# A change to a kernel

A Trainium2 kernel in Tile for eight cores. Each change is traced through the code before it is run; then its result is given, and at the end why.

## The inputs

From the reference program:

~~~python
kernel_name = 'mk_adj_resnorm_d2_adj_r2_90cfc2'
~~~

The reference program's inputs, by name, type and shape, before any split over the cores:

~~~text
x: bfloat16 [4096, 128]
adj: bfloat16 [4096, 4096]
L0_gnn_x2: bfloat16 [4096, 128]
L0_gnn_eps1: bfloat16 [1]
L0_gnn_eps2: bfloat16 [1]
L0_gnn_W1: bfloat16 [3, 128, 128]
L0_gnn_b1: bfloat16 [3, 128]
L0_gnn_W2: bfloat16 [3, 128, 128]
L0_gnn_b2: bfloat16 [3, 128]
L0_gnn_Wm: bfloat16 [128, 256]
L0_gnn_bm: bfloat16 [128]
L1_gnn_gcn_w: bfloat16 [128, 128]
L1_gnn_gcn_b: bfloat16 [128]
L1_gnn_ln_g: bfloat16 [128]
L1_gnn_ln_b: bfloat16 [128]
L1_gnn_w_in: bfloat16 [128, 512]
L1_gnn_conv_w: bfloat16 [256, 4]
L1_gnn_conv_b: bfloat16 [256]
L1_gnn_w_xp: bfloat16 [256, 40]
L1_gnn_w_dt: bfloat16 [8, 256]
L1_gnn_b_dt: bfloat16 [256]
L1_gnn_A_log: bfloat16 [256, 16]
L1_gnn_D_skip: bfloat16 [256]
L1_gnn_w_out: bfloat16 [256, 128]
~~~

## The kernel

This version passes the check below.

~~~python
from contextlib import ExitStack
import concourse.bass as bass
from concourse import mybir
from concourse.libnrt import ArmIdentity
from concourse.masks import make_identity
from concourse.replica_groups import get_dma_mask_from_physical
BF = mybir.dt.bfloat16
F32 = mybir.dt.float32
AF = mybir.ActivationFunctionType
ALU = mybir.AluOpType
GROUP = [list(range(8))]
N = 4096
KB = 32
NS = 2
W = 259
OD, EV = 2, 131
EPS = 1e-5
ARMS = {}
for _k in range(512):
    _a = ArmIdentity(_k, n=512)
    ARMS[(_a.node_id_4, _a.logical)] = _a.pa
def to_first(arm):
    rank = arm.logical % 8
    cores = [ARMS[(arm.node_id_4, arm.logical - rank + r)] for r in range(8)]
    return rank, cores[0], [get_dma_mask_from_physical(c.phys, cores[0].phys) for c in cores]
def input_shard_spec():
    return {}
def kernel(tc, ins, outs):
    nc = tc.nc
    out = outs[0]
    pid_s = nc.sync.partition_id()
    pid_v = nc.vector.partition_id()
    ET = mybir.EngineType
    with (
        tc.tile_pool(name="cst", bufs=1) as cst,
        tc.tile_pool(name="big", bufs=1) as big,
        tc.tile_pool(name="wk", bufs=2) as wk,
        tc.tile_pool(name="ps", bufs=1, space=bass.MemoryType.PSUM) as ps,
        ExitStack() as late,
        tc.manual_schedule(engines={ET.PE, ET.Activation, ET.DVE, ET.Pool, ET.SP}),
    ):
        early = ExitStack()
        st1 = early.enter_context(tc.tile_pool(name="st1", bufs=1))
        ps1 = early.enter_context(tc.tile_pool(name="ps1", bufs=1, space=bass.MemoryType.PSUM))
        def mm(o, l, r, st=True, sp=True):
            nc.tensor.matmul(o, l, r, start=st, stop=sp)
        nc.scalar.preload_act_table_set("natural_log_exp_and_others")
        adj = ins["adj"]
        adj_v = adj[:, :].rearrange("(b p two) k -> b two p k", p=128, two=2)
        adj_n = [st1.tile([128, N], BF, name="adjn", bufs=4) for _ in range(2 * NS)]
        def load_adj(i, pieces, which=None):
            w = N // pieces
            for c in which or range(pieces):
                nc.sync.dma_start(
                    out=adj_n[i][:, c * w:(c + 1) * w],
                    in_=adj_v[bass.ds(pid_s + (i // 2) * 8, 1), i % 2, :, c * w:(c + 1) * w].rearrange("u p k -> (u p) k"),
                )
        xk = st1.tile([128, 16, 2, 128], BF, name="xk")
        x2k = st1.tile([128, 16, 2, 128], BF, name="x2k")
        halo = st1.tile([6, N], BF, name="halo")
        def load_x(t, name):
            v = ins[name][:, :].rearrange("(b p two) f -> p b two f", p=128, two=2)
            for c in range(4):
                nc.sync.dma_start(out=t[:, 4 * c:4 * c + 4], in_=v[:, 4 * c:4 * c + 4])
        load_adj(0, 4)
        wrap = nc.sync.snap((pid_s * 256 + (N - 3)) % N)
        nc.sync.dma_start(out=halo[0:3, :], in_=adj[bass.ds(wrap, 3), :])
        nc.sync.dma_start(out=halo[3:6, :], in_=adj[bass.ds(pid_s * 256 + 2045, 3), :])
        load_x(xk, "x")
        load_adj(1, 4)
        load_x(x2k, "L0_gnn_x2")
        load_adj(2, 4, (0, 1))
        w_nat = cst.tile([128, 8, 128], BF, name="w_nat")
        for t, name in enumerate(("L0_gnn_W1", "L0_gnn_W2")):
            nc.sync.dma_start(out=w_nat[:, 3 * t:3 * t + 3, :], in_=ins[name][:, :, :].rearrange("l o f -> o l f"))
        nc.sync.dma_start(out=w_nat[:, 6:8, :], in_=ins["L0_gnn_Wm"][:, :].rearrange("o (t f) -> o t f", t=2))
        load_adj(2, 4, (2, 3))
        load_adj(3, 2)
        ident = cst.tile([128, 128], BF, name="ident")
        make_identity(nc, ident[:])
        gd = nc.gpsimd.dma_start
        bcol_b = cst.tile([128, 9], BF, name="bcol_b")
        for t, name in enumerate(("L0_gnn_eps1", "L0_gnn_eps2")):
            gd(out=bcol_b[:, 6 + t:7 + t], in_=ins[name][:].rearrange("(u o) -> u o", u=1).to_broadcast([128, 1]))
        for t, name in enumerate(("L0_gnn_b1", "L0_gnn_b2")):
            gd(out=bcol_b[:, 3 * t:3 * t + 3], in_=ins[name][:, :].rearrange("l o -> o l"))
        bm_b = cst.tile([128, 128], BF, name="bm_b")
        gd(out=bm_b[:], in_=ins["L0_gnn_bm"][:].rearrange("(u o) -> u o", u=1).to_broadcast([128, 128]))
        gd(out=bcol_b[:, 8:9], in_=ins["L1_gnn_gcn_b"][:].rearrange("(p o) -> p o", o=1))
        OFF_CB, OFF_DT = 0, 256
        brow = cst.tile([128, 512], BF, name="brow")
        nc.vector.memset(brow[:], 0.0)
        junk0 = ps.tile([128, 512], F32, name="junk0", tag="c", bufs=2)
        for _ in range(8):
            mm(junk0[:], brow[:, 0:128], brow[:])
        w_xp = cst.tile([128, 2, 40], BF, name="w_xp")
        gd(out=w_xp[:], in_=ins["L1_gnn_w_xp"][:, :].rearrange("(a p) k -> p a k", p=128))
        w_in = cst.tile([128, 512], BF, name="w_in")
        gd(out=w_in[:], in_=ins["L1_gnn_w_in"][:, :])
        cw_b = cst.tile([128, 2, 4], BF, name="cw_b")
        w_dt = cst.tile([8, 256], BF, name="w_dt")
        alog_b = cst.tile([128, 4], BF, name="alog_b")
        gcn_w = cst.tile([128, 128], BF, name="gcn_w")
        lng_b = cst.tile([128, 2], BF, name="lng_b")
        dsk_b = cst.tile([128, 2], BF, name="dsk_b")
        w_out = cst.tile([128, 2, 128], BF, name="w_out")
        nc.sync.dma_start(out=cw_b[:], in_=ins["L1_gnn_conv_w"][:, :].rearrange("(a p) k -> p a k", p=128))
        nc.sync.dma_start(out=w_dt[:], in_=ins["L1_gnn_w_dt"][:, :])
        alog_v = ins["L1_gnn_A_log"][:, :].rearrange("(a c h d) n -> c (d n) a h", a=2, c=8, h=2)
        for a in range(2):
            nc.sync.dma_start(out=alog_b[:, 2 * a:2 * a + 2], in_=alog_v[bass.ds(pid_s, 1), :, a, :].rearrange("u p h -> (u p) h"))
        for o, name in ((OFF_CB, "L1_gnn_conv_b"), (OFF_DT, "L1_gnn_b_dt")):
            nc.sync.dma_start(out=brow[0:1, o:o + 256], in_=ins[name][:].rearrange("(u o) -> u o", u=1))
        nc.sync.dma_start(out=gcn_w[:], in_=ins["L1_gnn_gcn_w"][:, :])
        for t, name in enumerate(("L1_gnn_ln_g", "L1_gnn_ln_b")):
            nc.sync.dma_start(out=lng_b[:, t:t + 1], in_=ins[name][:].rearrange("(p o) -> p o", o=1))
        nc.sync.dma_start(out=dsk_b[:], in_=ins["L1_gnn_D_skip"][:].rearrange("(a p) -> p a", p=128))
        nc.sync.dma_start(out=w_out[:], in_=ins["L1_gnn_w_out"][:, :].rearrange("(a p) o -> p a o", p=128))
        ones = cst.tile([128, 256], BF, name="ones")
        nc.vector.memset(ones[:], 1.0)
        mean_m = cst.tile([128, 128], BF, name="mean_m")
        nc.vector.memset(mean_m[:], 1.0 / 128)
        eighth = cst.tile([128, 128], BF, name="eighth")
        nc.vector.memset(eighth[:], 0.125)
        epsc = cst.tile([128, 1], F32, name="epsc")
        nc.vector.memset(epsc[:], EPS)
        c40 = cst.tile([128, 1], F32, name="c40")
        nc.vector.memset(c40[:], 40.0)
        hmask = cst.tile([128, 8], F32, name="hmask")
        nc.vector.memset(hmask[:], 1.0)
        nc.vector.memset(hmask[:, 0:1], 0.0)
        SW = 4 + NS * 1024
        states = [cst.tile([128, SW], BF, name=f"state{q}") for q in range(4)]
        for q in range(4):
            nc.gpsimd.memset(states[q][:], 0.0)
        CW, BW = 516, 4098
        cb = cst.tile([128, 6 * CW + NS * BW], BF, name="cb")
        BO = [2 * CW, 4 * CW + BW]
        SL = [0, CW, 2 * CW + BW, 3 * CW + BW, 4 * CW + 2 * BW, 5 * CW + 2 * BW]
        CO = [[SL[i] for i in o] for o in ((1, 0, 2, 3), (4, 5, 3, 2))]
        bs = [cb[:, o:o + 2048].rearrange("p (r e m) -> p r e m", r=8, e=2) for o in BO]
        cs = [cb[:, o + 2048:o + 4096].rearrange("p (e r m) -> p e r m", e=2, r=8) for o in BO]
        for o in SL:
            nc.vector.memset(cb[:, o:o + 1], 0.0)
            nc.vector.memset(cb[:, o + 513:o + 514], 0.0)
        for j in range(NS):
            nc.vector.memset(cb[:, BO[j] + 4096:BO[j] + BW], 0.0)
        xs_dt = [cst.tile([128, 8, 128], BF, name=f"xsdt{j}") for j in range(NS)]
        for t in xs_dt:
            nc.vector.memset(t[64:128].rearrange("p r m -> p (r m)"), 0.0)
        xs_du = [cst.tile([32, 8, 256], BF, name=f"xsdu{j}") for j in range(NS)]
        hm = cst.tile([128, 1], F32, name="hm")
        cen_m = cst.tile([128, 128], BF, name="cen_m")
        w_t = cst.tile([128, 8, 128], BF, name="w_t")
        bcol = cst.tile([128, 9], F32, name="bcol")
        xb = cst.tile([128, NS, 2, 128], BF, name="xb")
        def setup_l0():
            nc.vector.tensor_copy(hm[:], hmask[:, bass.ds(pid_v, 1)])
            nc.vector.tensor_tensor(cen_m[:], ident[:], mean_m[:], ALU.subtract)
            pt = ps.tile([128, 8, 128], BF, name="pt", tag="c", bufs=2)
            for i in range(8):
                nc.tensor.transpose(pt[:, i, :], w_nat[:, i, :], ident[:])
            nc.scalar.copy(w_t[:], pt[:])
        def setup_cols():
            nc.vector.tensor_copy(bcol[:], bcol_b[:])
            nc.vector.tensor_scalar(bcol[:, 6:8], bcol[:, 6:8], 2.0, None, ALU.add)
        def setup_res():
            for j in range(NS):
                nc.vector.tensor_tensor(
                    xb[:, j], xk[:, bass.ds(pid_v + 8 * j, 1)].rearrange("p u two f -> p (u two) f"),
                    bm_b[:].unsqueeze(1).to_broadcast([128, 2, 128]), ALU.add)
        e0 = cst.tile([128, 4, 128], BF, name="e0")
        e1 = cst.tile([128, 4, 128], BF, name="e1")
        es = cst.tile([128, 4, 128], BF, name="es")
        sel8 = cst.tile([8, 128], BF, name="sel8")
        rsel = cst.tile([128, 2, 4, 128], BF, name="rsel")
        a_sc = cst.tile([128, 4], F32, name="a_sc")
        mrow = cst.tile([128, W], BF, name="mrow")
        nc.vector.memset(mrow[:], 0.0)
        lnb_m = cst.tile([128, W], BF, name="lnb_m")
        lng = cst.tile([128, 2], F32, name="lng")
        dsk = cst.tile([128, 2], F32, name="dsk")
        cw = cst.tile([128, 2, 4], F32, name="cw")
        diag = cst.tile([128, 4, 2, 128], BF, name="diag")
        w_k = cst.tile([128, 4, 2, 128], BF, name="w_k")
        xdt_t = cst.tile([8, 2, 128], BF, name="xdt_t")
        w_c = cst.tile([128, 2, 256], BF, name="w_c")
        w_bc = cst.tile([128, 2, 2, 128], BF, name="w_bc")
        def setup_bc():
            for t in range(2):
                for a in range(2):
                    nc.gpsimd.tensor_copy(
                        w_bc[:, a, t, :].rearrange("p (d n) -> p d n", n=16),
                        w_xp[:, a, 8 + 16 * t:24 + 16 * t].unsqueeze(1).to_broadcast([128, 8, 16]),
                    )
        def setup_sel():
            for t, e in ((0, e0), (1, e1)):
                nc.gpsimd.tensor_copy(
                    e[:].rearrange("p (a h) (d n) -> p a (h d) n", a=2, n=16),
                    ident[:, 0:64].rearrange("p (a e c) -> p e a c", a=2, e=2)[:, t].unsqueeze(3).to_broadcast([128, 2, 16, 16]),
                )
            nc.gpsimd.tensor_add(es[:], e0[:], e1[:])
            nc.gpsimd.tensor_copy(
                sel8[:].rearrange("p (d n) -> p d n", n=16), ident[0:8, 0:8].unsqueeze(2).to_broadcast([8, 8, 16]))
        def setup_diag():
            nc.gpsimd.tensor_copy(cw[:], cw_b[:])
            for k in range(4):
                for a in range(2):
                    nc.gpsimd.tensor_scalar(diag[:, k, a, :], ident[:], cw[:, a, k:k + 1], 0.0, ALU.mult, ALU.add)
        def setup_wk(k):
            pk = ps.tile([128, 2, 128], F32, name="pk", tag="c", bufs=2)
            for a in range(2):
                mm(pk[:, a, :], ones[:, 0:128], diag[:, k, a, :])
            nc.vector.tensor_tensor(w_k[:, k, :, :], pk[:], w_in[:, 0:256].rearrange("p (a c) -> p a c", a=2), ALU.mult)
        def setup_wc1():
            pt = ps.tile([8, 2, 128], BF, name="pt8", tag="c", bufs=2)
            for a in range(2):
                nc.tensor.transpose(pt[:, a, :], w_xp[:, a, 0:8], ident[:])
            nc.vector.tensor_copy(xdt_t[:], pt[:])
        def setup_wc2():
            pk = ps.tile([128, 2, 256], F32, name="pk2", tag="c", bufs=2)
            for a in range(2):
                mm(pk[:, a, :], xdt_t[:, a, :], w_dt[:])
            nc.vector.tensor_copy(w_c[:], pk[:])
        def setup_rsel(t):
            pt = ps.tile([128, 4, 128], BF, name="pt", tag="c", bufs=2)
            for q in range(4):
                nc.tensor.transpose(pt[:, q, :], (e0, e1)[t][:, q, :], ident[:])
            nc.vector.tensor_copy(rsel[:, t, :, :], pt[:])
        w_outc = cst.tile([128, 2, 128], BF, name="w_outc")
        def setup_out():
            for a in range(2):
                st = wk.tile([128, 6], F32, name="st")
                nc.vector.bn_stats(st[:], w_out[:, a, :])
                mv = wk.tile([128, 1, 2], F32, name="mv")
                nc.vector.bn_aggr(mv[:, 0, :], st[:])
                nc.vector.tensor_scalar(w_outc[:, a, :], w_out[:, a, :], mv[:, 0, 0:1], None, ALU.subtract)
        def setup_a():
            nc.scalar.activation(a_sc[:], alog_b[:], AF.Exp)
            nc.vector.tensor_scalar(a_sc[:], a_sc[:], -1.0, None, ALU.mult)
            nc.vector.tensor_copy(lng[:], lng_b[:])
            nc.vector.tensor_copy(dsk[:], dsk_b[:])
            for c0, c1 in ((0, OD), (EV - 1, EV)):
                nc.vector.tensor_scalar(mrow[0:1, c0:c1], hm[0:1, :].to_broadcast([1, c1 - c0]), 1e30, -1e30, ALU.mult, ALU.add)
            nc.vector.tensor_copy(lnb_m[:], lng_b[:, 1:2].to_broadcast([128, W]))
            nc.vector.tensor_scalar(lnb_m[:, 0:OD], lnb_m[:, 0:OD], hm[:], None, ALU.mult)
            nc.vector.tensor_scalar(lnb_m[:, EV - 1:EV], lnb_m[:, EV - 1:EV], hm[:], None, ALU.mult)
        adj_t = big.tile([128, KB, NS * W], BF, name="adj_t")
        x_new = cst.tile([128, NS, 2, 128], BF, name="x_new")
        x_all = big.tile([128, 16, 2, 128], BF, name="x_all")
        g_ps = [ps.tile([128, W], F32, name=f"g{j}", tag=f"g{j}") for j in range(NS)]
        axs = [ps1.tile([128, 2, 128], F32, name="ax", tag="ax", bufs=2) for i in range(4)]
        def layer_norm(srcs, dsts, on_act=0):
            n = len(srcs)
            mv = wk.tile([128, n, 2], F32, name="mv")
            for i, src in enumerate(srcs):
                st = wk.tile([128, 6], F32, name="st")
                nc.vector.bn_stats(st[:], src)
                nc.vector.bn_aggr(mv[:, i, :], st[:])
            yield
            lv = wk.tile([128, n, 1], F32, name="lv")
            nc.scalar.activation(lv[:], mv[:, :, 1:2], AF.Ln, bias=epsc[:])
            nc.scalar.activation(lv[:], lv[:], AF.Exp, scale=-0.5)
            yield
            for i in range(n - on_act, n):
                nb = wk.tile([128, 1], F32, name="nb")
                nc.vector.scalar_tensor_tensor(nb[:], mv[:, i, 0:1], -1.0, lv[:, i, :], ALU.mult, ALU.mult)
                nc.scalar.activation(dsts[i], srcs[i], AF.Identity, bias=nb[:], scale=lv[:, i, :])
            for i in range(n - on_act):
                nc.vector.tensor_scalar(dsts[i], srcs[i], mv[:, i, 0:1], lv[:, i, :], ALU.subtract, ALU.mult)
        def l1_products(i, j, r0=0, r1=8):
            for r in range(r0, r1):
                b, two = (i // 2) * 8 + r, i % 2
                mm(g_ps[j][:], x_all[:, b, two, :], adj_t[:, 2 * b + two, j * W:(j + 1) * W], i == 0 and r == 0, i == 3 and r == 7)
        def tcol(i):
            return (i // 2) * W + (EV, OD)[i % 2]
        def tr(i, b):
            pt = ps.tile([128, 8, 128], BF, name="pt", tag="t", bufs=2)
            for k in range(8):
                kb = b * 8 + k
                src = adj_n[i][:, (kb // 2) * 256:(kb // 2 + 1) * 256].rearrange("p (m two) -> p two m", two=2)[:, kb % 2, :]
                nc.tensor.transpose(pt[:, k, :], src, ident[:])
            dst = adj_t[:, b * 8:(b + 1) * 8, tcol(i):tcol(i) + 128]
            if b % 2 and i < 2:
                nc.scalar.copy(dst, pt[:])
            else:
                nc.vector.tensor_copy(dst, pt[:])
        def prod(i, g):
            t = g // 4
            for kb in range((g % 4) * 8, (g % 4) * 8 + 8):
                mm(axs[i][:, t, :], (xk, x2k)[t][:, kb // 2, kb % 2, :], adj_t[:, kb, tcol(i):tcol(i) + 128], kb == 0, kb == KB - 1)
        def l0_chain(i):
            j, two = i // 2, i % 2
            h2 = wk.tile([128, 2, 128], BF, name="h2")
            nc.vector.tensor_tensor(h2[:], axs[i][:], bcol[:, 6:8].unsqueeze(2).to_broadcast([128, 2, 128]), ALU.mult)
            hs = [h2[:, 0, :], h2[:, 1, :]]
            yield
            for l in range(3):
                for t in range(2):
                    pl = ps.tile([128, 128], F32, name="pl", tag="t" if i == 3 else "c", bufs=2)
                    mm(pl[:], w_t[:, 3 * t + l, :], hs[t])
                    h = wk.tile([128, 128], BF, name=f"h{t}", bufs=3)
                    if t == 0 or i < 3:
                        nc.scalar.activation(h[:], pl[:], AF.Relu, bias=bcol[:, 3 * t + l:3 * t + l + 1])
                    else:
                        nc.vector.tensor_scalar(h[:], pl[:], bcol[:, 3 * t + l:3 * t + l + 1], 0.0, ALU.add, ALU.max)
                    hs[t] = h[:]
                yield
            pl = ps.tile([128, 128], F32, name="pl", tag="t" if i == 3 else "c", bufs=2)
            mm(pl[:], ident[:], xb[:, j, two, :], True, False)
            for t in range(2):
                mm(pl[:], hs[t], w_t[:, 6 + t, :], False, t == 1)
            yield from layer_norm([pl[:]], [x_new[:, j, two, :]])
            dst = x_all[:, j * 8:(j + 1) * 8, two, :]
            with tc.collective(replica_groups=GROUP, shared_outs=[dst], sems=1) as cc:
                (sem,) = cc.sems
                inc = cc.remote_dma_broadcast_einops(dst, x_new[:, j, two, :], remote_sem=sem, repeat="R p f -> S p R f")
                cc.wait_inc(sem, inc, acquire=[dst])
            yield
        def halo_tr(pt, k0, k1):
            for kb in range(k0, k1):
                src = halo[:, (kb // 2) * 256:(kb // 2 + 1) * 256].rearrange("p (m two) -> p two m", two=2)[:, kb % 2, :]
                nc.tensor.transpose(pt[:, kb, :], src, ident[0:6, 0:6])
        def halo_cols(pt):
            for j in range(NS):
                nc.vector.tensor_copy(adj_t[:, :, j * W:j * W + 1], pt[:, :, 3 * j:3 * j + 1])
                nc.vector.tensor_copy(adj_t[:, :, j * W + 1:j * W + 2], pt[:, :, 3 * j + 2:3 * j + 3])
                nc.vector.tensor_copy(adj_t[:, :, j * W + EV - 1:j * W + EV], pt[:, :, 3 * j + 1:3 * j + 2])
        setup_sel()
        setup_bc()
        setup_diag()
        for b in range(4):
            tr(0, b)
        pth = ps.tile([128, KB, 6], BF, name="pth", tag="c", bufs=2)
        for g in range(4):
            halo_tr(pth, 8 * g, 8 * g + 8)
            prod(0, g)
        tr(1, 0)
        halo_cols(pth)
        tr(1, 1)
        prod(1, 0)
        tr(1, 2)
        prod(1, 1)
        tr(1, 3)
        prod(1, 2)
        prod(0, 4)
        prod(1, 3)
        for g in range(5, 8):
            prod(0, g)
        setup_cols()
        c0, c1, c2, c3 = (l0_chain(i) for i in range(4))
        next(c0)
        tr(2, 0)
        prod(1, 4)
        tr(2, 1)
        prod(1, 5)
        setup_l0()
        prod(1, 6)
        tr(2, 2)
        prod(1, 7)
        next(c0)
        next(c1)
        tr(2, 3)
        setup_res()
        prod(2, 0)
        next(c0)
        prod(2, 1)
        tr(3, 0)
        next(c0)
        prod(2, 2)
        tr(3, 1)
        next(c0)
        prod(2, 3)
        prod(2, 4)
        next(c0)
        prod(2, 5)
        next(c0)
        next(c1)
        tr(3, 2)
        prod(2, 6)
        next(c1)
        tr(3, 3)
        prod(2, 7)
        next(c2)
        next(c1)
        prod(3, 0)
        next(c1)
        prod(3, 1)
        next(c1)
        prod(3, 2)
        prod(3, 3)
        next(c1)
        next(c2)
        prod(3, 4)
        next(c2)
        prod(3, 5)
        next(c2)
        prod(3, 6)
        next(c2)
        prod(3, 7)
        next(c2)
        next(c3)
        next(c2)
        l1_products(0, 0, 0, 4)
        next(c3)
        l1_products(0, 0, 4, 8)
        next(c3)
        l1_products(0, 1, 0, 4)
        next(c3)
        l1_products(0, 1, 4, 8)
        next(c3)
        setup_wk(0)
        setup_wk(1)
        l1_products(1, 0, 0, 2)
        next(c3)
        l1_products(1, 0, 2, 8)
        next(c3)
        setup_wk(2)
        setup_wk(3)
        setup_a()
        setup_wc1()
        l1_products(2, 0)
        setup_wc2()
        l1_products(3, 0)
        early.close()
        sc = late.enter_context(tc.tile_pool(name="sc", bufs=2, reuse_waits="tile"))
        ps2 = late.enter_context(tc.tile_pool(name="ps2", bufs=1, space=bass.MemoryType.PSUM, reuse_waits="tile"))
        zg = cst.tile([128, NS, 2, 2, 128], BF, name="zg")
        skip = cst.tile([128, NS, 2, 2, 128], BF, name="skip")
        kept = {}
        def chain(j):
            def pst(shape, name, tag=None):
                return ps.tile(shape, F32, name=name, tag=tag or ("c", "t")[j], bufs=2)
            gt = wk.tile([128, W], BF, name="gt")
            nc.scalar.copy(gt[:], g_ps[j][:])
            yield
            ph = pst([128, W], "ph")
            if j == 0:
                mm(ph[:], ones[:, 0:128], mrow[:], True, False)
            mm(ph[:], gcn_w[:], gt[:], j == 1, True)
            hr = wk.tile([128, W], BF, name="hr")
            if j == 0:
                nc.scalar.activation(hr[:], ph[:], AF.Relu, bias=bcol[:, 8:9])
            else:
                nc.vector.tensor_scalar(hr[:], ph[:], bcol[:, 8:9], 0.0, ALU.add, ALU.max)
            yield
            pc = pst([128, W], "pc")
            mm(pc[:], cen_m[:], hr[:])
            sq = wk.tile([128, W], BF, name="sq")
            if j == 0:
                nc.scalar.activation(sq[:], pc[:], AF.Square)
            else:
                pcs = wk.tile([128, W], BF, name="pcs", bufs=1)
                nc.vector.tensor_copy(pcs[:], pc[:])
                nc.vector.tensor_tensor(sq[:], pcs[:], pcs[:], ALU.mult)
                pc = pcs
            yield
            pv = pst([128, W], "pv")
            mm(pv[:], mean_m[:], sq[:])
            rs = wk.tile([128, W], F32, name="rsw")
            nc.scalar.activation(rs[:], pv[:], AF.Ln, bias=epsc[:])
            nc.scalar.activation(rs[:], rs[:], AF.Exp, scale=-0.5)
            yield
            hn = wk.tile([128, W], BF, name="hn")
            nc.vector.tensor_tensor(hn[:], pc[:], rs[:], ALU.mult)
            h = wk.tile([128, W], BF, name="hln")
            if j == 0:
                nc.vector.scalar_tensor_tensor(h[:], hn[:], lng[:, 0:1], lnb_m[:], ALU.mult, ALU.add)
            else:
                nc.vector.tensor_scalar(h[:], hn[:], lng[:, 0:1], lng[:, 1:2], ALU.mult, ALU.add)
            yield
            taps = ((OD - 2, EV - 1, OD - 1, EV), (EV - 1, OD - 1, EV, OD))
            ev = wk.tile([128, 2, 256], F32, name="ev")
            u = wk.tile([128, 2, 2, 128], BF, name="u")
            uf = u[:].rearrange("p a e m -> p a (e m)")
            pxs = []
            for a in range(2):
                px = pst([128, 2, 128], "px")
                pxf = px[:].rearrange("p e m -> p (e m)")
                mm(pxf, brow[:, OFF_CB + a * 128:OFF_CB + (a + 1) * 128], ones[:, 0:256], True, False)
                for e in range(2):
                    for k in range(4):
                        mm(px[:, e, :], w_k[:, k, a, :], h[:, taps[e][k]:taps[e][k] + 128], False, e == 1 and k == 3)
                if j == 0:
                    nc.vector.tensor_scalar(ev[:, a, :], pxf, -40.0, None, ALU.max)
                pxs.append(pxf)
            yield
            for a in range(2):
                if j == 0:
                    nc.scalar.activation(ev[:, a, :], ev[:, a, :], AF.Exp, scale=-1.0)
                else:
                    nc.scalar.activation(ev[:, a, :], pxs[a], AF.Relu, bias=c40[:])
                    nc.scalar.activation(ev[:, a, :], ev[:, a, :], AF.Exp, scale=-1.0, bias=c40[:])
            for a in range(2):
                nc.scalar.activation(ev[:, a, :], ev[:, a, :], AF.Ln, bias=1.0)
            for a in range(2):
                nc.scalar.activation(ev[:, a, :], ev[:, a, :], AF.Exp, scale=-1.0)
            if j:
                yield
            for a in range(2):
                nc.vector.tensor_tensor(uf[:, a, :], pxs[a], ev[:, a, :], ALU.mult)
                if j or a:
                    yield
            pd = pst([128, 2, 256], "pd", "c")
            for o in range(2):
                mm(pd[:, o, :], brow[:, OFF_DT + o * 128:OFF_DT + (o + 1) * 128], ones[:, 0:256], True, False)
                for a in range(2):
                    mm(pd[:, o, :], w_c[:, a, o * 128:(o + 1) * 128], uf[:, a, :], False, a == 1)
            if j == 1:
                yield
            pbc = pst([128, 2, 256], "pbc", "c")
            for t in range(2):
                for a in range(2):
                    mm(pbc[:, t, :], w_bc[:, a, t, :], uf[:, a, :], a == 0, a == 1)
            bcb = wk.tile([128, 4, 128], BF, name="bcb")
            if j == 0:
                nc.vector.tensor_copy(bcb[:], pbc[:].rearrange("p t (e m) -> p (t e) m", e=2))
            else:
                nc.scalar.copy(bcb[:], pbc[:].rearrange("p t (e m) -> p (t e) m", e=2))
            yield
            av = wk.tile([128, 2, 256], F32, name="av")
            nc.scalar.activation(av[:], pd[:], AF.Abs)
            nc.scalar.activation(av[:], av[:], AF.Exp, scale=-1.0)
            if j:
                yield
            nc.scalar.activation(av[:], av[:], AF.Ln, bias=1.0)
            yield
            sdt = wk.tile([128, 2, 2, 128], BF, name="sdt")
            nc.vector.scalar_tensor_tensor(sdt[:].rearrange("p a e m -> p a (e m)"), pd[:], 0.0, av[:], ALU.max, ALU.add)
            yield
            sdu = wk.tile([128, 2, 2, 128], BF, name="sdu")
            nc.vector.tensor_tensor(sdu[:], sdt[:], u[:], ALU.mult)
            kept[j] = (h, u, bcb, sdu, sdt)
            yield
        def exchange(j):
            dt_d, du_d = xs_dt[j][0:64, :, :], xs_du[j][:]
            b_d, c_d = bs[j], cs[j]
            with tc.collective(replica_groups=GROUP, shared_outs=[dt_d, du_d, b_d, c_d], sems=4) as cc:
                s0, s1, s2, s3 = cc.sems
                yield
                h, u, bcb, sdu, sdt = kept[j]
                def send_b():
                    return cc.remote_dma_broadcast_einops(b_d, bcb[:, 0:2, :], remote_sem=s2, repeat="R p g m -> S p R g m")
                def send_t():
                    return cc.remote_dma_broadcast_einops(
                        dt_d, sdt[:].rearrange("p a e m -> p (a e) m"), remote_sem=s0,
                        rearrange="R (S c) g m -> S (g c) R m", sizes=dict(S=8))
                def send_u():
                    return cc.remote_dma_broadcast_einops(
                        du_d, sdu[:].rearrange("p a e m -> p a (e m)"), remote_sem=s1,
                        rearrange="R (S c) a f -> S (a c) R f", sizes=dict(S=8))
                if j == 0:
                    inc_b, inc_t, inc_u = send_b(), send_t(), send_u()
                else:
                    inc_u, inc_t, inc_b = send_u(), send_t(), send_b()
                inc_c = cc.remote_dma_broadcast_einops(c_d, bcb[:, 2:4, :], remote_sem=s3, repeat="R p g m -> S p g R m")
                cc.wait_inc(s0, inc_t, acquire=[dt_d])
                cc.wait_inc(s1, inc_u, acquire=[du_d])
                cc.wait_inc(s2, inc_b, acquire=[b_d])
                cc.wait_inc(s3, inc_c, acquire=[c_d])
            yield
        skz = cst.tile([128, 2, 2, 128], BF, name="skz")
        gates = {}
        def gate_cb(j):
            pr = wk.tile([128, 128], BF, name="pr", bufs=1)
            bcb = kept[j][2]
            nc.gpsimd.tensor_tensor(pr[:], bcb[:, 0, :], bcb[:, 2, :], ALU.mult)
            yield
            pcb = ps.tile([128, 128], F32, name="pcb", tag="c", bufs=2)
            mm(pcb[:], eighth[:], pr[:])
            cbs = wk.tile([128, 128], F32, name=f"cbs{j}", bufs=1)
            if j:
                nc.scalar.copy(cbs[:], pcb[:])
            else:
                nc.vector.tensor_copy(cbs[:], pcb[:])
            gates["cb", j] = cbs
        def gate_tcb(j):
            tcb = wk.tile([128, 2, 128], BF, name="tcb", bufs=1)
            nc.gpsimd.tensor_tensor(
                tcb[:], kept[j][3][:, :, 0, :], gates["cb", j][:].unsqueeze(1).to_broadcast([128, 2, 128]), ALU.mult)
            gates["tcb", j] = tcb
        def gate_z(j):
            h, u, bcb, sdu, sdt = kept[j]
            pz = ps.tile([128, 2, 2, 128], F32, name="pz", tag="c", bufs=2)
            for a in range(2):
                for e in range(2):
                    mm(pz[:, a, e, :], w_in[:, 256 + a * 128:384 + a * 128], h[:, (EV, OD)[e]:(EV, OD)[e] + 128])
            pzf = pz[:].rearrange("p a e m -> p a (e m)")
            nc.scalar.copy(zg[:, j].rearrange("p a e m -> p a (e m)"), pzf)
            yield
            ez = wk.tile([128, 2, 256], F32, name="ez", tag="av")
            nc.scalar.activation(ez[:], pzf, AF.Relu, bias=c40[:])
            yield
            nc.scalar.activation(ez[:], ez[:], AF.Exp, scale=-1.0, bias=c40[:])
            yield
            nc.scalar.activation(ez[:], ez[:], AF.Ln, bias=1.0)
            yield
            sg = wk.tile([128, 2, 256], BF, name=f"sg{j}", bufs=1)
            nc.scalar.activation(sg[:], ez[:], AF.Exp, scale=-1.0)
            gates[j] = sg
            yield
        def gate_u(j):
            u = kept[j][1]
            for a in range(2):
                if j:
                    nc.scalar.mul(skip[:, j, a], u[:, a], dsk[:, a:a + 1])
                else:
                    nc.vector.tensor_scalar(skip[:, j, a], u[:, a], dsk[:, a:a + 1], None, ALU.mult)
        def gate_skip(j):
            (nc.vector if j else nc.gpsimd).tensor_tensor(
                skip[:, j, :, 0, :], skip[:, j, :, 0, :], gates["tcb", j][:], ALU.add)
        def gate_mul(eng, z, sg):
            eng.tensor_tensor(z, z, sg, ALU.mult)
        def by_row(j):
            return gates[j][:].rearrange("p a (e m) -> p a e m", e=2)
        def gate_skz():
            for e in range(2):
                nc.vector.tensor_tensor(skz[:, :, e, :], skip[:, 1, :, e, :], zg[:, 1, :, e, :], ALU.mult)
        steps = [(j, hf, q) for j in range(NS) for hf in range(2) for q in range(4)]
        NST = len(steps)
        live = {}
        def s_dma(s, n):
            j, hf, q = steps[s]
            r0 = 4 * hf
            ur = sc.tile([128, 2, 1024], BF, name="ur", bufs=2)
            for k in range(n):
                nc.sync.dma_start(
                    out=ur[:, k],
                    in_=xs_du[j][8 * (q + k):8 * (q + k) + 8, r0:r0 + 4, :].rearrange("p r f -> p (r f)").unsqueeze(1).to_broadcast([8, 16, 1024]))
                live[s + k] = dict(ur=ur)
        def s_exp(s):
            j, hf, q = steps[s]
            d = live[s]
            xf = xs_dt[j][:, 4 * hf:4 * hf + 4, :].rearrange("p r m -> p (r m)")
            if s == 0:
                s_sel(0)
            pa = ps2.tile([128, 2, 512], F32, name="pa")
            mm(pa[:, 0, :], e0[:, q, :], xf)
            mm(pa[:, 1, :], e1[:, q, :], xf)
            if s == 0:
                s_sel(1)
            psm = ps.tile([128, 512], F32, name="psm", tag="g0")
            mm(psm[:], es[:, q, :], xf)
            d["a01"] = sc.tile([128, 2, 512], BF, name="a01", bufs=3)
            nc.scalar.activation(d["a01"][:], pa[:], AF.Exp, scale=a_sc[:, q:q + 1])
            d["ap"] = sc.tile([128, 512], F32, name="ap", bufs=3)
            nc.scalar.activation(d["ap"][:], psm[:], AF.Exp, scale=a_sc[:, q:q + 1])
        def s_bb0():
            bbs = sc.tile([128, 2, 4, 2, 128], BF, name="bb", bufs=2)
            live[0]["bb"] = bbs[:, 0]
            for e in range(2):
                nc.vector.tensor_tensor(bbs[:, 0, :, e, :], live[0]["sel", e], bs[0][:, 0:4, e, :], ALU.mult)
                yield
        def s_bb(s, n=1):
            j, hf, q = steps[s]
            bbs = sc.tile([128, 2, 4, 2, 128], BF, name="bb", bufs=2)
            for k in range(n):
                live[s + k]["bb"] = bbs[:, k]
            b = bs[j][:, 4 * hf:4 * hf + 4]
            nc.vector.tensor_tensor(
                bbs[:, 0:n].rearrange("p k r e m -> p k (r e m)"), live[s]["ur"][:, 0:n],
                b.rearrange("p r e m -> p (r e m)").unsqueeze(1).to_broadcast([128, n, 1024]), ALU.mult)
        def s_sel(e):
            o = ps.tile([128, 4, 128], F32, name="sel", tag="c", bufs=2)
            mm(o[:], sel8[:], xs_du[0][0:8, 0:4, e * 128:(e + 1) * 128])
            live[0]["sel", e] = o[:]
        def s_w(s):
            j, hf, q = steps[s]
            d = live[s]
            d["w"] = sc.tile([128, 512], BF, name="w", bufs=3)
            (nc.vector if s == 0 else nc.gpsimd).tensor_tensor(
                d["w"][:].rearrange("p (r m) -> p r m", r=4), d["bb"][:, :, 0, :],
                d["a01"][:, 1, :].rearrange("p (r m) -> p r m", r=4), ALU.mult)
        def s_cas(s):
            j, hf, q = steps[s]
            d = live[s]
            nc.gpsimd.tensor_tensor(
                cb[:, CO[j][q] + 1:CO[j][q] + 513], cs[j][:, 0, 4 * hf:4 * hf + 4, :].rearrange("p r m -> p (r m)"), d["a01"][:, 0, :], ALU.mult)
        def s_beta(s):
            d = live[s]
            d["pb"] = ps.tile([128, 512], F32, name="pb", tag="t", bufs=2)
            mm(d["pb"][:].rearrange("p (r m) -> p r m", r=4), ident[:], d["bb"][:, :, 1, :], True, False)
            mm(d["pb"][:], ident[:], d["w"][:], False, True)
        def s_scan(s):
            j, hf, q = steps[s]
            d = live[s]
            st = states[q]
            o = (2 * j + hf) * 512
            init = 0.0 if o == 0 else st[:, o + 1:o + 2]
            nc.vector.tensor_tensor_scan(st[:, o + 2:o + 514], d["ap"][:], d["pb"][:], init, ALU.mult, ALU.add)
        def s_y(s):
            j, hf, q = steps[s]
            d = live[s]
            st = states[q]
            o = (2 * j + hf) * 512
            d["y"] = sc.tile([128, 2, 514], BF, name="y")
            c_lo, c_hi = CO[j][q], BO[j] + 3072 + 512 * hf
            if s == NST - 2:
                nc.gpsimd.tensor_tensor(d["y"][:, 1, 0:256], cb[:, c_hi:c_hi + 256], st[:, o + 2:o + 258], ALU.mult)
                nc.vector.tensor_tensor(d["y"][:, 0, 0:514], cb[:, c_lo:c_lo + 514], st[:, o:o + 514], ALU.mult)
                nc.vector.tensor_tensor(d["y"][:, 1, 256:512], cb[:, c_hi + 256:c_hi + 512], st[:, o + 258:o + 514], ALU.mult)
                return
            for m0, m1 in ((0, 514),) if s < NST - 1 else ((0, 258), (258, 514)):
                ca = cb[:, c_lo + m0:c_lo + m1]
                sa = st[:, o + m0:o + m1]
                c = bass.AP(ca.tensor, ca.offset, [list(ca.ap[0]), [c_hi - c_lo, 2], [1, m1 - m0]])
                sv = bass.AP(sa.tensor, sa.offset, [list(sa.ap[0]), [2, 2], [1, m1 - m0]])
                nc.vector.tensor_tensor(d["y"][:, :, m0:m1], c, sv, ALU.mult)
        ys = {}
        def s_out(s, half=None):
            j, hf, q = steps[s]
            d = live[s]
            split = s >= NST - 4
            for h in range(2 if split else 1):
                if half not in (None, h):
                    continue
                if q == 0:
                    live["yp", h] = ps.tile([128, 512], F32, name="yp", tag=f"g{1 - h}")
                yp = live["yp", h]
                y = d["y"]
                m0, m1 = (256 * h, 256 * h + 256) if split else (0, 512)
                if s == NST - 2:
                    if h == 0:
                        for e, g in ((0, 0), (0, 1), (1, 1), (1, 0)):
                            mm(live["yp", g][:, 0:256], rsel[:, e, q, :], y[:, e, 256 * g + 1 - e:256 * g + 257 - e], False, False)
                    continue
                mm(yp[:, 0:m1 - m0], rsel[:, 1, q, :], y[:, 1, m0:m1], q == 0, False)
                mm(yp[:, 0:m1 - m0], rsel[:, 0, q, :], y[:, 0, m0 + 1:m1 + 1], False, q == 3)
                if q == 3:
                    if hf == 0:
                        ys[j] = sc.tile([64, 8, 128], BF, name="ys")
                    yd = ys[j][:, 4 * hf + m0 // 128:4 * hf + m1 // 128, :].rearrange("p r m -> p (r m)")
                    nc.scalar.copy(yd, yp[0:64, 0:m1 - m0])
        yrs, pos = {}, {}
        fas = [sc.tile([128, 8, 256], BF, name=f"fa{j}", bufs=1) for j in range(NS)]
        odd = sc.tile([128, NS, 128], BF, name="odd", bufs=1)
        def y_bcast(j, cc, sem):
            yr = yrs[j]
            inc = cc.remote_dma_broadcast_einops(
                yr[:], ys[j][:], remote_sem=sem, rearrange="R (g c) S m -> S (R c) g m", sizes=dict(g=4))
            cc.wait_inc(sem, inc, acquire=[yr[:]])
        def send_y(j):
            yrs[j] = sc.tile([128, 4, 128], BF, name="yr")
            with tc.collective(replica_groups=GROUP, shared_outs=[yrs[j][:]], sems=1) as cc:
                yield
                y_bcast(j, cc, cc.sems[0])
            yield
        def finale():
            yrs[1] = sc.tile([128, 4, 128], BF, name="yr")
            outs_ = [yrs[1][:]] + [t[:, 1:8, 0:128] for t in fas] + [t[:, :, 128:256] for t in fas]
            with tc.collective(replica_groups=GROUP, shared_outs=outs_, sems=2 * NS + 3) as cc:
                yield
                y_bcast(1, cc, cc.sems[2 * NS + 2])
                out_early(0)
                out_y(0)
                gate_skip(1)
                gate_mul(nc.vector, zg[:, 1, :, 1, :], by_row(1)[:, :, 1, :])
                gate_skz()
                out_early(1)
                out_y(1)
                out_norm(0)
                out_send(0, cc)
                out_store(0, cc)
                out_norm(1)
                out_send(1, cc)
                out_store(1, cc)
                out_done(cc)
                cc.wait_inc(
                    cc.sems[2 * NS + 1], NS * nc.gpsimd.remote_dma_broadcast_local_sem_inc,
                    acquire_for_writing=[odd[:]], block_collective=True)
            yield
        def out_early(j):
            pos[j] = [ps.tile([128, 128], F32, name=f"po{e}", tag="tc"[j], bufs=2)[:] for e in range(2)]
            for e in range(2):
                out_part(j, e)
        def out_part(j, e):
            mm(pos[j][e], ident[:], x_new[:, j, e, :], True, False)
            for a in range(2 if j else 0):
                mm(pos[j][e], skz[:, a, e, :], w_outc[:, a, :], False, False)
        def out_y(j):
            ygs = [sc.tile([128, 2, 128], BF, name=f"yg{e}") for e in range(2)]
            yr = yrs[j][:].rearrange("p (a e) m -> p a e m", e=2)
            if j == 0:
                for e in range(2):
                    nc.vector.tensor_tensor(ygs[e][:], yr[:, :, e, :], skip[:, j, :, e, :], ALU.add)
            for e in range(2):
                nc.vector.tensor_tensor(ygs[e][:], ygs[e][:] if j == 0 else yr[:, :, e, :], zg[:, j, :, e, :], ALU.mult)
            if j == 0:
                nc.vector.tensor_tensor(ygs[1][:], ygs[1][:], by_row(0)[:, :, 1, :], ALU.mult)
            for e in range(2):
                for a in range(2):
                    mm(pos[j][e], ygs[e][:, a, :], w_outc[:, a, :], False, a == 1)
        def out_norm(j):
            dsts = [fas[j][:, 0, 0:128], odd[:, j, :]]
            var = wk.tile([128, 2], F32, name="var")
            for e in range(2):
                nc.scalar.activation(dsts[e], pos[j][e], AF.Square, scale=128.0 ** -0.5, accum_out=var[:, e:e + 1])
            rstd = wk.tile([128, 2], F32, name="rstd")
            nc.scalar.activation(rstd[:], var[:], AF.Ln, bias=epsc[:])
            nc.scalar.activation(rstd[:], rstd[:], AF.Exp, scale=-0.5)
            nc.scalar.mul(dsts[0], pos[j][0], rstd[:, 0:1])
            nc.vector.tensor_scalar(dsts[1], pos[j][1], rstd[:, 1:2], None, ALU.mult)
        def out_send(j, cc):
            fa, sem = fas[j], cc.sems[j]
            for arm in tc.SwitchCoreId([ET.Pool]):
                rank, first, masks = to_first(arm)
                if rank:
                    cc.remote_dma(
                        fa[:, rank, 0:128], fa[:, 0, 0:128], remote_sem=sem,
                        pid=first.pnc, routing_id=first.rid, dma_engine_mask=masks[rank], local_sem=cc.sems[NS])
            inc = cc.remote_dma_broadcast_einops(
                fa[:, :, 128:256], odd[:, j, :], remote_sem=cc.sems[NS + 1 + j], repeat="R p f -> S p R f",
                local_sem=cc.sems[2 * NS + 1])
            cc.wait_inc(cc.sems[NS + 1 + j], inc, acquire=[fa[:, :, 128:256]])
        def out_store(j, cc):
            fa, sem = fas[j], cc.sems[j]
            for arm in tc.SwitchCoreId([ET.Pool, ET.SP]):
                rank, first, masks = to_first(arm)
                if rank == 0:
                    cc.wait_inc(sem, sum(m.bit_count() for m in masks[1:]), acquire=[fa[:, 1:8, 0:128]])
                    nc.sync.dma_start(
                        out=out[j * 2048:(j + 1) * 2048, :].rearrange("(r p two) f -> p r (two f)", p=128, two=2), in_=fa[:])
        def out_done(cc):
            for arm in tc.SwitchCoreId([ET.Pool]):
                rank, first, masks = to_first(arm)
                if rank:
                    cc.wait_inc(
                        cc.sems[NS], NS * masks[rank].bit_count(),
                        acquire_for_writing=[t[:, 0, 0:128] for t in fas], block_collective=True)
        c0, c1 = chain(0), chain(1)
        junk = ps2.tile([128, 2, 512], F32, name="junk", tag="pa")
        junks = [junk[:, 0, :]]
        def warm(n=1):
            for _ in range(n):
                mm(junks[-1], ident[:], adj_t[:, 0, 0:512])
        setup_out()
        next(c0)
        l1_products(1, 1, 0, 2)
        next(c0)
        l1_products(1, 1, 2, 7)
        next(c0)
        l1_products(1, 1, 7, 8)
        l1_products(2, 1, 0, 3)
        next(c0)
        l1_products(2, 1, 3, 8)
        l1_products(3, 1)
        next(c1)
        next(c0)
        next(c0)
        next(c1)
        warm(1)
        next(c1)
        warm(1)
        next(c0)
        next(c1)
        warm(3)
        next(c1)
        next(c0)
        next(c0)
        next(c1)
        next(c0)
        next(c0)
        x0 = exchange(0)
        next(x0)
        next(x0)
        next(x0, None)
        cb0 = gate_cb(0)
        next(cb0)
        warm(1)
        setup_rsel(0)
        setup_rsel(1)
        warm(2)
        next(cb0, None)
        gate_u(0)
        gate_tcb(0)
        gate_skip(0)
        next(c1)
        def bg_gen():
            yield from gate_z(0)
            next(cb1, None)
            yield from gate_z(1)
        bg = bg_gen()
        cb1 = gate_cb(1)
        junks.append(ps.tile([128, 512], F32, name="junk2", tag="g1")[:])
        s_dma(1, 1)
        s_dma(2, 2)
        live[0] = {}
        s_exp(0)
        bb0 = s_bb0()
        next(bb0)
        next(c1)
        warm(2)
        next(bb0)
        s_exp(1)
        s_w(0)
        s_cas(0)
        s_beta(0)
        next(c1)
        s_bb(1)
        next(c1)
        LAST = NST - 1
        for s in range(LAST):
            if s % 2 == 0 and s + 4 < NST:
                s_dma(s + 4, 2)
            if s + 2 < NST:
                s_exp(s + 2)
            if 3 <= s <= 7 or (s > 8 and s % 4):
                next(bg, None)
            if s and s % 2 == 0:
                if s < LAST - 1:
                    s_out(s - 2)
                s_out(s - 1)
            if s == LAST - 3:
                s_bb(s + 2, 2)
            s_scan(s)
            if s % 2 == 0 and s + 2 < LAST - 1:
                s_bb(s + 2, 2)
            if s == 2:
                next(c1)
                next(c1)
            if s == LAST - 1:
                s_cas(LAST)
                s_scan(LAST)
                s_y(s)
            elif s % 2:
                s_y(s - 1)
                s_y(s)
            if s < LAST - 2:
                s_w(s + 1)
                s_cas(s + 1)
                s_beta(s + 1)
            elif s == LAST - 2:
                s_w(s + 1)
                s_beta(s + 1)
                s_w(LAST)
                s_cas(s + 1)
                junks.append(ps2.tile([128, 2, 512], F32, name="junk3", tag="pa")[:, 0, :])
                s_out(s - 1)
                s_beta(LAST)
            else:
                for _ in bg:
                    pass
                gate_u(1)
                gate_tcb(1)
                gate_mul(nc.gpsimd, zg[:, 1, :, 0, :], by_row(1)[:, :, 0, :])
                warm(5)
                s_out(s)
                s_y(LAST)
                s_out(LAST)
            if s == 0:
                next(c1)
            if s < 2:
                next(c1)
            if s == 0:
                x1 = exchange(1)
                next(x1)
            if s == 2:
                next(x1)
                next(x1, None)
            if s == 6:
                next(cb1)
            if s in (7, 12):
                open_y = finale() if s > 8 else send_y(0)
                next(open_y)
            if s == 8:
                gate_mul(nc.gpsimd, zg[:, 0, :, 0, :], by_row(0)[:, :, 0, :])
            if s == 9:
                next(open_y)
                next(open_y, None)
        next(open_y)
        next(open_y, None)
~~~

## The check

Each version is built for the chip and then run in the instruction-level simulator with its race detector on. The run must end, and the outputs must be finite and agree with the reference within bounds. A version can fail by a data race, a semaphore race, a deadlock, NaN or inf, wrong values, a read of memory that it has not written, or a refusal by the build. The simulator fills memory that was never written with NaN and refuses most reads of bytes that still belong to an earlier tile. Tile gives a tile its slot at its first write; tiles of one tag take their slots in the order in which the code first writes them, while other ready work may be reordered; a deadlock over slots is found when the kernel is built.

## Change 1, to the kernel above

~~~diff
--- before.py
+++ after.py
@@ -628,7 +628,7 @@
                     out=ur[:, k],
                     in_=xs_du[j][8 * (q + k):8 * (q + k) + 8, r0:r0 + 4, :].rearrange("p r f -> p (r f)").unsqueeze(1).to_broadcast([8, 16, 1024]))
                 live[s + k] = dict(ur=ur)
-        def s_exp(s):
+        def s_exp(s, between=None):
             j, hf, q = steps[s]
             d = live[s]
             xf = xs_dt[j][:, 4 * hf:4 * hf + 4, :].rearrange("p r m -> p (r m)")
@@ -637,8 +637,8 @@
             pa = ps2.tile([128, 2, 512], F32, name="pa")
             mm(pa[:, 0, :], e0[:, q, :], xf)
             mm(pa[:, 1, :], e1[:, q, :], xf)
-            if s == 0:
-                s_sel(1)
+            if between:
+                between()
             psm = ps.tile([128, 512], F32, name="psm", tag="g0")
             mm(psm[:], es[:, q, :], xf)
             d["a01"] = sc.tile([128, 2, 512], BF, name="a01", bufs=3)
@@ -661,7 +661,7 @@
                 bbs[:, 0:n].rearrange("p k r e m -> p k (r e m)"), live[s]["ur"][:, 0:n],
                 b.rearrange("p r e m -> p (r e m)").unsqueeze(1).to_broadcast([128, n, 1024]), ALU.mult)
         def s_sel(e):
-            o = ps.tile([128, 4, 128], F32, name="sel", tag="c", bufs=2)
+            o = ps.tile([128, 4, 128], F32, name="sel", tag="t", bufs=2)
             mm(o[:], sel8[:], xs_du[0][0:8, 0:4, e * 128:(e + 1) * 128])
             live[0]["sel", e] = o[:]
         def s_w(s):
@@ -885,16 +885,15 @@
         s_dma(1, 1)
         s_dma(2, 2)
         live[0] = {}
-        s_exp(0)
+        s_exp(0, lambda: s_sel(1))
         bb0 = s_bb0()
         next(bb0)
         next(c1)
         warm(2)
         next(bb0)
-        s_exp(1)
         s_w(0)
         s_cas(0)
-        s_beta(0)
+        s_exp(1, lambda: s_beta(0))
         next(c1)
         s_bb(1)
         next(c1)
~~~

### Trace

1. The diff, hunk by hunk.
 - `def s_exp(s, between=None):` gains a callable parameter. No memory is touched by this line alone.
 - Inside `s_exp`, `if s == 0: s_sel(1)` becomes `if between: between()`, between the two `pa` matmuls and the `psm` matmul. This concerns PE order and the tags "pa" and "g0". The earlier `if s == 0: s_sel(0)` is not in the diff and stays.
 - `s_sel` allocates its [128, 4, 128] F32 tile (2048 bytes, one bank) under tag "t" instead of "c", both with `bufs=2`.
 - At the start of the scan part, `s_exp(0)` becomes `s_exp(0, lambda: s_sel(1))`. `s_exp(1)` moves behind `s_w(0)` and `s_cas(0)`, and `s_beta(0)` runs inside it.

2. The callable. In `s_exp(0, lambda: s_sel(1))` the callable runs at the place where `s_sel(1)` stood, so PE order for step 0 is unchanged: sel 0, pa, pa, sel 1, psm. Calls from the loop, `s_exp(s + 2)`, pass nothing, and s is at least 2 there, so nothing was lost for them. This hunk closes.

3. Operands. `s_sel` still writes one PSUM bank from `sel8` and `xs_du[0][0:8, ...]`, both SBUF. `s_beta(0)` reads `d["bb"]` and `d["w"]`. `live[0]["bb"]` is set at the first `next(bb0)`, `live[0]["w"]` by `s_w(0)`, and both come before `s_exp(1, ...)`. No name is read before it exists. The bank total is also unchanged: g0 1, g1 1, "c" 2, "t" 2, and `pa` 2 make 8.

4. Moved `s_exp(1)`. Its `pa` has the pool's `bufs=1`, so its matmuls need the release of step 0's `pa`, whose only reader is the ACT Exp into `a01`. That Exp is issued in `s_exp(0)`. `psm` under "g0" needs the Exp into `ap` of step 0, also issued there. `s_w(0)` on DVE and `s_cas(0)` on Pool read only step 0's `a01`. No cycle arises from this move alone.

5. Tag "t": who holds its two slots when `s_sel(0)` first writes? The users of "t" before this point are the `tr` tiles, the `pl` tiles of `l0_chain(3)`, and chain 1, where `pst` takes `tag or ("c", "t")[j]`. For j = 1 that gives `ph`, `pc`, `pv`, then two `px` tiles. `pd` and `pbc` name "c".

6. Yields of `chain(1)`, counted: 1 gt, 2 hr, 3 sq, 4 rs, 5 h, 6 both `px` written, 7 the ev activations (`if j: yield`), 8 `uf[:, 0, :]`, 9 `uf[:, 1, :]`, 10 pd, 11 bcb, 12 av Abs and Exp, 13 Ln, 14 sdt, 15 sdu.

7. Calls of `next(c1)`, counted: the first follows `l1_products(3, 1)`. Five more follow before `x0 = exchange(0)`, so call 6 writes both `px`. Call 7 follows `gate_skip(0)`. Call 8 stands after the first `next(bb0)`. Calls 9 and 10 stand around `s_bb(1)`. In the loop, s = 0 makes calls 11 and 12, s = 1 call 13, and s = 2 calls 14 and 15, after which `next(x1)` reads `kept[1]`. The total of 15 agrees with the yields, so the positions hold.

8. At `s_exp(0)` chain 1 therefore stands after yield 7. Both `px` tiles have been written into "t", two tiles in two slots. Their last readers are `nc.vector.tensor_tensor(uf[:, a, :], pxs[a], ev[:, a, :], ALU.mult)`: a = 0 in call 8 and a = 1 in call 9. Does the ACT work of call 7 free them? It reads `pxs[a]` in the Relu and puts the result in `ev`, but the DVE multiply still reads `pxs[a]` itself (for j = 1 `pxs` holds the PSUM view, not a copy). Both slots stay occupied.

9. `s_sel(0)` needs a slot of "t", and the earliest to come free is that of `px` a = 0, after call 8's multiply on DVE. In code order DVE gets first `next(bb0)`:
`nc.vector.tensor_tensor(bbs[:, 0, :, e, :], live[0]["sel", e], bs[0][:, 0:4, e, :], ALU.mult)` with e = 0, and only then `next(c1)`, call 8. That first multiply reads sel 0.

10. The chain closes: the sel 0 matmul on PE waits for the release of `px` 0. That release waits for the DVE multiply of call 8. That multiply stands behind `bb0`'s e = 0 multiply on DVE, which waits for the sel 0 matmul.
Could DVE take call 8 first? The kernel opens `tc.manual_schedule(engines={ET.PE, ET.Activation, ET.DVE, ET.Pool, ET.SP})`, which names DVE and PE, so their written order stands. The Trainium skill also describes the VectorE queue as strict FIFO, so a waiting multiply at its head is not passed.

11. The second sel tile has the same trouble one step on. `s_sel(1)` sits in PE order before `psm` of step 0 and needs `px` a = 1, whose last reader is call 9, after the second `next(bb0)`, which reads sel 1. Even if sel 0 were granted, e = 1 would form another cycle.

12. Does the version before the change escape it? There sel lay in "c". The tiles of "c" before it are `pcb` and the two `pt` of `setup_rsel`, whose readers are all issued earlier. `s_beta(0)` was the first "t" user after `px`, and it came after call 8, and `s_beta(1)` after call 9. The old order respected these lifetimes; the retag breaks them.

13. The remaining place: `s_beta(0)` within `s_exp(1)` takes "t" after both sel tiles, whose readers (`bb0` twice) come before it. It adds nothing of its own.

14. Weighing. The cycle over "t" (sel 0, `bb0` e = 0, `uf` a = 0, `px` 0) comes from fixed program order and does not depend on timing. No race or value fault is met earlier. A deadlock over slots is found while the kernel is built, so the expected first failure is a deadlock reported there.

Verdict before the run: it deadlocks (chance of passing: 3 in 100).

### Result

The version deadlocked.

~~~text
concourse.bass_interp.DeadlockException: Deadlock detected!
Tile ur_1269 (needed by I-1270, InstDMACopy from kernel.py::627) is waiting for a slot of tag 'ur' (without tag= or offset=, a tile's tag is its name) of pool 'sc' (bufs=2); all of that tag's slots are held by ur_1220, ur_1222.
Tile sel_1225 (needed by I-1226, InstMatmult from kernel.py::46) is waiting for a slot of tag 't' of pool 'ps' (bufs=2); all of that tag's slots are held by px_1151, px_1161.
If the tiles on a line above must be live at the same time, raise bufs= for their tag or give some of them another tag.
Core 0, ins I-1228, InstMatmult from kernel.py::46 deadlocked waiting for instruction I-1226, InstMatmult from kernel.py::46 to start in instruction I-1228
Core 0, ins I-1229, InstMatmult from kernel.py::46 deadlocked waiting for instruction I-1228, InstMatmult from kernel.py::46 to start in instruction I-1229
Core 0, ins I-1235, InstActivation from kernel.py::645 deadlocked waiting for instruction I-1229, InstMatmult from kernel.py::46 to complete in instruction I-1235
Core 0, ins I-1235, InstActivation from kernel.py::645 deadlocked waiting for instruction I-1228, InstMatmult from kernel.py::46 to complete in instruction I-1235
Core 0, ins I-1237, InstActivation from kernel.py::647 deadlocked waiting for instruction I-1233, InstMatmult from kernel.py::46 to complete in instruction I-1237
Core 0, ins I-1237, InstActivation from kernel.py::647 deadlocked waiting for instruction I-1235, InstActivation from kernel.py::645 to start in instruction I-1237
Core 0, ins I-1239, InstTensorTensor from kernel.py::652 deadlocked waiting for instruction I-1226, InstMatmult from 
~~~

## Trying a fix

Step 10 found this cycle and step 11 its second half: sel_1225, needed by I-1226, waits for tag 't' of pool 'ps' (bufs=2), held by px_1151 and px_1161. The repair must issue both px readers on DVE before bb0; moving those calls keeps the retag.

~~~diff
--- before.py
+++ after.py
@@ -886,8 +886,9 @@
         s_dma(2, 2)
         live[0] = {}
+        next(c1)
+        next(c1)
         s_exp(0, lambda: s_sel(1))
         bb0 = s_bb0()
         next(bb0)
-        next(c1)
         warm(2)
         next(bb0)
@@ -895,5 +896,4 @@
         s_cas(0)
         s_exp(1, lambda: s_beta(0))
-        next(c1)
         s_bb(1)
         next(c1)
~~~

Calls 8 and 9 contain only the two DVE multiplies, whose ev inputs come from call 7, so both px tiles can be released before either sel matmul. Both bb0 readers then precede s_beta(0), which needs one slot of 't'. The count of c1 calls stays 15. The ur wait should vanish once s_bb(1) runs. The remaining risk is a second cycle from s_beta(0) inside s_exp(1), but its w, bb and freed slot all come from earlier code. Chance of passing: 94 in 100.

The patched version passed the check.

The run confirms that the reordered calls, with `sel` still in "t", end the deadlock; the patched version was not run on a chip. It cures the fault but orders more than needed: "must issue both px readers" is false, since sel 1 can take sel 0's slot after `bb0` e = 0, so moving call 8 alone should do, untested. "step 11 its second half" fails likewise. Given up: `bb0` ahead of chain 1's multiplies. Another place is `sel` back in "c".

## Why change 1 failed

When all of its tag's slots are held, a tile that takes a slot needs the last use of one holder, here its last reader, to be reachable without the new tile. Under `manual_schedule` that reader may not stand on its engine behind the new tile's own reader. The rule comes from the code's order and the message's slot line. Before the change `sel` lay in "c", whose earlier readers were all issued, and "t" was next taken by `s_beta(0)`, after call 8.

On a chip. The build stops while the instructions are being ordered, so no program exists and nothing reaches a chip.

The trace in hindsight. Steps 8 to 10 hold and decide it. The counts were redone: 15 yields and 15 calls agree, and the PSUM sum of 8 banks holds. The "only" in step 4 is too narrow: `s_w(0)` also reads `d["bb"]`, and `s_cas(0)` also reads `cs`. The list of "c" tiles in step 12 leaves out earlier ones, such as chain 0's `pd` and `pbc`; their readers are issued earlier too, so its conclusion holds. Step 11 goes too far: with sel 0 granted, `bb0` e = 0 can run and release its slot, which sel 1 can take, so `px` 1 need not be free and no second cycle follows. The result settles the doubt in step 10, whether DVE could take call 8 first: it did not. The trace did not mention the `ur` wait, which likely follows from the same stop: `s_bb(1)`, a reader of `ur`, stands behind the stuck multiply. The patched version leaves the `ur` lines as they were and passes.

To carry over. When a PSUM tile is moved to another tag under a manual schedule, list the tiles holding that tag's slots at its first write. Check that the last use of at least one of them can run without the new tile: neither its place in its engine's queue nor a wait on another engine may put it behind the new tile's write or read.
